# Pipeline reordering across the vector, scalar and tensor engines in the attention/routing slots, with the attention value build cut to two vector instructions

A Trainium2 kernel in raw Bass, reviewed for correctness before it was run.

## The reference

~~~python
import numpy as np
import jax
import jax.numpy as jnp
def _softmax(x, axis=-1):
    return jax.nn.softmax(x, axis=axis)
def _gelu(x):
    return jax.nn.gelu(x, approximate=True)
def _silu(x):
    return jax.nn.silu(x)
def _sigmoid(x):
    return jax.nn.sigmoid(x)
def _layernorm(x, axis=-1, eps=1e-05):
    m = jnp.mean(x, axis=axis, keepdims=True)
    v = jnp.var(x, axis=axis, keepdims=True)
    return (x - m) / jnp.sqrt(v + eps)
def _scatter_add(tgt, idx, src, axis=0):
    return tgt.at[idx].add(src)
def _segment_sum(src, seg, n):
    return jax.ops.segment_sum(src, seg, n)
kernel_name = 'mk_adj_ffn_d1_adj_r2_c212f1'
def setup_inputs(seed: int=0):
    np.random.seed(seed)
    _w = jnp.asarray
    def _rec_inputs():
        import jax
        import jax.numpy as jnp
        _gk = jax.random.key(seed)
        x = -0.0005207 + 1.001 * jax.random.normal(jax.random.fold_in(_gk, 1), (16, 512, 128), jnp.float32)
        _a = jax.random.bernoulli(jax.random.fold_in(_gk, 2), 0.00390625, (16, 512, 512))
        _a = jnp.logical_or(_a, jnp.swapaxes(_a, -1, -2))
        _a = jnp.logical_or(_a, jnp.eye(512, dtype=bool))
        adj = _a.astype(jnp.int32)
        return (x, adj)
    x, adj = _rec_inputs()
    def _L0_gnn_setup():
        import jax, jax.numpy as jnp
        import numpy as np
        B, N, F_IN, F_OUT, H = (8, 512, 128, 128, 4)
        HD = F_OUT // H
        NEG_SLOPE = 0.2
        key = jax.random.key(seed)
        k1, k2, k3 = jax.random.split(key, 3)
        x = jax.random.normal(k1, (B, N, F_IN), dtype=jnp.float32)
        adj = jnp.ones((B, N, N), dtype=jnp.int32)
        W = jax.random.normal(k2, (F_IN, F_OUT), dtype=jnp.float32) / np.sqrt(F_IN)
        a = jax.random.normal(k3, (H, 2 * HD), dtype=jnp.float32) * np.sqrt(2.0 / (H + 2 * HD))
        return {'x': x, 'adj': adj, 'W': W, 'a': a}
    _L0_gnn_all = _L0_gnn_setup()
    _L0_gnn_in = {k: v for k, v in _L0_gnn_all.items() if k in ('W', 'a')}
    del _L0_gnn_all
    def _L0_ffn_setup():
        import jax, jax.numpy as jnp
        import numpy as np
        B, S, D, H, E, K = (8, 4096, 128, 512, 8, 2)
        key = jax.random.key(seed)
        ks = jax.random.split(key, 7)
        s_in = 1.0 / np.sqrt(D)
        s_hid = 1.0 / np.sqrt(H)
        return {'x': jax.random.normal(ks[0], (B, S, D), dtype=jnp.float32), 'Wg': jax.random.uniform(ks[1], (E, D), jnp.float32, -s_in, s_in), 'bg': jax.random.uniform(ks[2], (E,), jnp.float32, -s_in, s_in), 'W1': jax.random.uniform(ks[3], (E, H, D), jnp.float32, -s_in, s_in), 'b1': jax.random.uniform(ks[4], (E, H), jnp.float32, -s_in, s_in), 'W2': jax.random.uniform(ks[5], (E, D, H), jnp.float32, -s_hid, s_hid), 'b2': jax.random.uniform(ks[6], (E, D), jnp.float32, -s_hid, s_hid)}
    _L0_ffn_all = _L0_ffn_setup()
    _L0_ffn_in = {k: v for k, v in _L0_ffn_all.items() if k in ('Wg', 'bg', 'W1', 'b1', 'W2', 'b2')}
    del _L0_ffn_all
    return {'x': x, 'adj': adj, 'L0_gnn_W': _L0_gnn_in['W'], 'L0_gnn_a': _L0_gnn_in['a'], 'L0_ffn_Wg': _L0_ffn_in['Wg'], 'L0_ffn_bg': _L0_ffn_in['bg'], 'L0_ffn_W1': _L0_ffn_in['W1'], 'L0_ffn_b1': _L0_ffn_in['b1'], 'L0_ffn_W2': _L0_ffn_in['W2'], 'L0_ffn_b2': _L0_ffn_in['b2']}
def reference(x, adj, L0_gnn_W, L0_gnn_a, L0_ffn_Wg, L0_ffn_bg, L0_ffn_W1, L0_ffn_b1, L0_ffn_W2, L0_ffn_b2):
    import jax
    import jax.numpy as jnp
    def _L0_gnn_ref(x, adj, W, a):
        import jax, jax.numpy as jnp
        import numpy as np
        B, N, F_IN, F_OUT, H = (8, 512, 128, 128, 4)
        HD = F_OUT // H
        NEG_SLOPE = 0.2
        Bq, Nq, _ = x.shape
        h = (x @ W).reshape(Bq, Nq, H, HD).transpose(0, 2, 1, 3)
        a1, a2 = (a[:, :HD], a[:, HD:])
        s1 = jnp.einsum('bhnd,hd->bhn', h, a1)
        s2 = jnp.einsum('bhmd,hd->bhm', h, a2)
        e = jax.nn.leaky_relu(s1[:, :, :, None] + s2[:, :, None, :], NEG_SLOPE)
        e = jnp.where(adj[:, None, :, :] == 0, -jnp.inf, e)
        attention = jax.nn.softmax(e, axis=-1)
        out = jnp.einsum('bhnm,bhmd->bhnd', attention, h)
        return out.transpose(0, 2, 1, 3).reshape(Bq, Nq, H * HD)
    def _L0_ffn_ref(x, Wg, bg, W1, b1, W2, b2):
        import jax, jax.numpy as jnp
        import numpy as np
        B, S, D, H, E, K = (8, 4096, 128, 512, 8, 2)
        gate_scores = jnp.einsum('bsd,ed->bse', x, Wg) + bg
        topk_scores, topk_idx = jax.lax.top_k(gate_scores, K)
        topk_probs = jax.nn.softmax(topk_scores, axis=-1)
        combine = jnp.sum(topk_probs[..., None] * jax.nn.one_hot(topk_idx, E, dtype=x.dtype), axis=-2)
        out = jnp.zeros_like(x)
        for e in range(E):
            h = jax.nn.relu(jnp.einsum('bsd,hd->bsh', x, W1[e]) + b1[e])
            y = jnp.einsum('bsh,dh->bsd', h, W2[e]) + b2[e]
            out = out + combine[..., e:e + 1] * y
        return out
    x = x + _L0_gnn_ref(_layernorm(x, axis=-1), adj, L0_gnn_W, L0_gnn_a)
    x = x + _L0_ffn_ref(_layernorm(x, axis=-1), L0_ffn_Wg, L0_ffn_bg, L0_ffn_W1, L0_ffn_b1, L0_ffn_W2, L0_ffn_b2)
    return x
_drawn_inputs = setup_inputs
def setup_inputs(seed=0):
    import zlib
    import numpy as np
    out = dict(_drawn_inputs(seed))
    spreads = {}
    factors = {'L0_ffn_b1': 4.41, 'L0_ffn_b2': 3.514}
    for name, (base, spread) in spreads.items():
        noise = np.random.default_rng([zlib.crc32(name.encode()), seed]).standard_normal(out[name].shape)
        drawn = base * np.exp(spread * noise) if base else spread * noise
        out[name] = jnp.asarray(drawn.astype(out[name].dtype))
    for name, factor in factors.items():
        out[name] = (out[name] * factor).astype(out[name].dtype)
    return out
~~~

## The kernel before

This version passed the check below.

Parts that the change does not touch are left out, as marked.

~~~python
from contextlib import ExitStack
import concourse.bass as bass
from concourse import mybir
ALU = mybir.AluOpType
ACT = mybir.ActivationFunctionType
AX = mybir.AxisListType
F32 = mybir.dt.float32
BF16 = mybir.dt.bfloat16
FP16 = mybir.dt.float16
I32 = mybir.dt.int32
P = 128
NB = 16
N = 512
D = 128
NT = N // P
H = 4
HD = D // H
E = 8
HID = 512
NC = HID // P
TOK = NB * N
TILES = TOK // P
EPS = 1e-5
SLOPE = 0.2
SHIFT = 60.0
VW = 2 * (HD + 1)
BLK = 256
BT = BLK // P
CAP = TOK + BLK
BLOCKS = 2 * TOK // BLK + E - 1
TAB = BLOCKS + 1
XS_ROWS = E * CAP + BLK
ROW = D + 2
XSCALE = 1024.0
C_ID, C_TRI, C_SEL, C_MASK, C_REV, C_BASE, C_TOK, C_IOTA, C_HALF, C_ONE = range(10)
_W = [P, P, H * P, H, E, E, TILES, TAB, NT, P]
_O = [sum(_W[:k]) for k in range(len(_W))]
NCONST = sum(_W)
# ... lines 39 to 64 left out
def ge(eng, sem, value):
    if isinstance(value, int) and value <= 0:
        return
    eng.wait_ge(sem, value)
def hold(eng, sem, value, turns):
    if isinstance(value, int) and value <= 0:
        return
    eng.wait_ge(sem, value)
    eng.sem_inc(turns, 1)
class Chain:
    def __init__(self, eng, sem, per, n):
        self.eng, self.sem, self.per, self.n, self.k = eng, sem, per, n, 0
# ... lines 77 to 79 left out
    def now(self):
        return self.n * self.per + self.k
    def wait(self):
        self.eng.wait_ge(self.sem, self.now())
    def after(self, k):
        self.eng.wait_ge(self.sem, self.n * self.per + k)
FAR = 1e30
ACT_HEADS = H - 1
FILLS = ACT_HEADS * NT
LN_STEPS, S_STEPS, MX_STEPS, ARG_STEPS, X_STEPS, ATT_STEPS, RT_STEPS = 8, 4, 2, 6, 4, 4, 24
RT_SEL, RT_DM = 13, 14
def build(nc, x, adj, W, a, Wg, bg, W1, b1, W2, b2, const, out):
    with ExitStack() as ctx:
        def sb(name, shape, dt=F32):
            return ctx.enter_context(nc.sbuf_tensor(name, shape, dt))
        def ps(name, shape, dt=F32):
            return ctx.enter_context(nc.psum_tensor(name, shape, dt))
        def sem(name):
            return ctx.enter_context(nc.semaphore(name))
        xs = nc.dram_tensor("expert_rows", [XS_ROWS, ROW], F32, kind="Internal").ap()
        ybuf = nc.dram_tensor("expert_out", [2 * TOK, D], F32, kind="Internal").ap()
# ... lines 101 to 115 left out
        G = sb("G", [P, 2, H, NT, N], BF16)
# ... lines 117 to 131 left out
        V = sb("V", [P, 2, 2, NT, H, VW])
        V3 = sb("V3", [P, 2, NT, H, VW], BF16)
        T = sb("T", [P, NT, H, 2, HD + 1])
# ... lines 135 to 147 left out
        OH = sb("OH", [P, 2, NT, E])
# ... lines 149 to 153 left out
        PR = sb("PR", [P, 2, TILES])
# ... lines 155 to 161 left out
        WT = sb("WT", [P, D])
# ... lines 163 to 197 left out
        TR = bank[4]
        HP = bank[5]
        MS = bank[7]
        AD = bank[4][:, :].bitcast(BF16).rearrange("p (a n) -> p a n", a=2)
# ... lines 202 to 226 left out
        S = {n: sem(n) for n in names.split()}
# ... lines 228 to 237 left out
        XSPLIT = 3 * NT
        SMALL = 8
        def slots(eng, body, last, first=-1):
            for s in range(first, 4):
                body(lambda k, s=s: Batch(s + k) if 0 <= s + k < NB else None)
# ... lines 243 to 245 left out
            for s in range(14, last + 1):
                body(lambda k, s=s: Batch(s + k) if 0 <= s + k < NB else None)
        def blocks(eng, body):
            for k in range(4):
                body(Batch(k))
# ... lines 251 to 253 left out
            for k in range(BLOCKS // 4 * 4, BLOCKS):
                body(Batch(k))
        def steps(eng, body):
            def fixed(s):
                return lambda k: Batch(s + k) if 0 <= s + k < BLOCKS else None
# ... lines 259 to 267 left out
        def _(sp):
            sp.dma_start(cst[:, :], const).then_inc(S["ld_const"], 16)
            sp.dma_start(Wr[:, :], W).then_inc(S["ld_small"], 16)
            for k in range(2):
                for h in range(H):
                    lo = HD * (1 - k)
                    sp.dma_start(acol[HD * h:HD * (h + 1), k:k + 1],
                                 a[h:h + 1, lo:lo + HD].rearrange("h d -> d h")).then_inc(S["ld_small"], 16)
            sp.dma_start(Wgr[:, :], Wg).then_inc(S["ld_small"], 16)
            sp.dma_start(b1r[:, :], b1.rearrange("e (c p) -> (e c) p", p=P)).then_inc(S["ld_small"], 16)
# ... lines 278 to 297 left out
            sp.wait_ge(S["pads_ready"], 16 * (E + 1))
            sp.wait_ge(scattered[0], 16 * 2 * NT * NB // 2)
            sp.wait_ge(scattered[1], 16 * 2 * NT * NB // 2)
            def load_rows(B):
                ge(sp, S["bt_ready"], B.n - 3)
# ... lines 303 to 321 left out
        def _(pool):
            def rstd(name, mv, rs, B, ready):
                hold(pool, ready, B.n * LN_STEPS + LN_STEPS, S["pool_turns"])
                c = Chain(pool, S[name], 2, B.n)
                c.did(pool.tensor_scalar(rs[:, :], mv[:, :, 1], 1.0, EPS, ALU.mult, ALU.add))
                hold(pool, S[name], c.now(), S["pool_turns"])
                c.did(pool.tensor_tensor(rs[:, :], rs[:, :], C(C_HALF), ALU.pow))
            def scatter(Z, js):
                if js[0] == 0:
                    hold(pool, S["rt_steps"], Z.n * RT_STEPS + RT_STEPS, S["pool_turns"])
                    hold(pool, S["hi_ready"], Z.n + 1, S["pool_turns"])
                    hold(pool, S["lo_ready"], Z.n + 1, S["pool_turns"])
                for j in js:
                    for k in range(2):
                        pool.indirect_dma_start(
                            xs, bass.IndirectOffsetOnAxis(ap=idx[:, Z.p, k, j:j + 1], axis=0),
                            rowt[:, Z.p, j, :], None).then_inc(scattered[Z.p], 16)
            def residual(R, half):
                ts = slice(2 * half, 2 * half + 2)
                hold(pool, S["t_steps"], R.n * NT + 2 * half + 2, S["pool_turns"])
                pool.tensor_tensor(T[:, ts, :, 0, :], T[:, ts, :, 0, :], T[:, ts, :, 1, :], ALU.add) \
                    .then_inc(S["sum_ready"], 1)
            def add(R, half):
                hold(pool, S["att_steps"], R.n * ATT_STEPS + 2 * half + 2, S["pool_turns"])
                xh = xr[:, bass.ds(R.n * NT + 2 * half, 2), :]
                pool.tensor_tensor(xh, xh, att[:, 2 * half:2 * half + 2, :], ALU.add).then_inc(S["x1_ready"], 1)
            def body(at):
                L, M, R, Q, Z = at(2), at(0), at(-1), at(-2), at(-3)
                if Q:
                    add(Q, 1)
                if Z:
                    scatter(Z, [0])
                if Q:
                    hold(pool, S["xn2_ready"], Q.n * NT, S["pool_turns"])
                    hold(pool, S["nb2_ready"], Q.n, S["pool_turns"])
                    rstd("rstd2", mv2, rs2, Q, S["ln2"])
                if M:
                    hold(pool, S["v_steps"], M.n * X_STEPS + X_STEPS, S["pool_turns"])
                    hold(pool, S["o_ready"], (M.n - 1) * NT, S["pool_turns"])
                    pool.tensor_tensor(V[:, M.p, 1].rearrange("p t h v -> p (t h v)"),
                                       V[:, M.p, 0].rearrange("p t h v -> p (t h v)"),
                                       Vhi[:, M.p, 0].rearrange("p t h v -> p (t h v)"), ALU.subtract) \
                        .then_inc(S["rest_ready"], 1)
                if Z:
                    scatter(Z, [1])
# ... lines 367 to 381 left out
            pool.dma_start(b2b[:, :, :].rearrange("p e d -> p (e d)"),
                           b2.rearrange("e d -> (e d)").partition_broadcast(P)).then_inc(S["small_ready"], 16)
            pool.dma_start(bgb[:, :], bg.partition_broadcast(P)).then_inc(S["small_ready"], 16)
            slots(pool, body, 18, -2)
            def send(B):
                hold(pool, S["bidx_steps"], B.n * 2 + 2, S["pool_turns"])
                hold(pool, S["y_ready"], B.n + 1, S["pool_turns"])
                for t in range(BT):
                    pool.indirect_dma_start(
                        ybuf, bass.IndirectOffsetOnAxis(ap=bidx[:, B.q, t:t + 1], axis=0),
                        ysb[:, B.q, t, :], None, bounds_check=2 * TOK - 1, oob_is_err=False) \
                        .then_inc(back[B.q], 16)
            blocks(pool, send)
        @block.scalar
        def _(act):
            act.wait_ge(S["scale_ready"], 1)
            for u in range(2 * E):
                act.wait_ge(S["w_pe"], u + 1)
                dst = W1h[:, 0, u, :] if u < E else W2h[:, 0, u - E, :, :].rearrange("p c d -> p (c d)")
                act.activation(dst, bank[u % 4][:, :], ACT.Copy,
                               scale=sc[:, 3:4] if u < E else sc[:, 7:8]).then_inc(S["w_act"], 1)
            def relu(M, ks):
                for k in ks:
                    h, mt = k // NT, k % NT
                    act.wait_ge(S["z_ready"], M.n * FILLS + k + 1)
                    if k == 0:
                        act.wait_ge(S["s_steps"], M.n * S_STEPS + S_STEPS)
                        ge(act, S["o_ready"], (M.n - 1) * NT)
                    act.activation(G[:, M.p, h, mt, :], zb[k % 2][:, :], ACT.Relu,
                                   bias=s2c[:, M.p, mt, h:h + 1]).then_inc(S["z_used"], 1)
            def normalise(dst, src, rs, nb, ready):
                for j in range(NT):
                    act.activation(dst[:, j, :], src[:, j, :], ACT.Identity, bias=nb[:, j:j + 1],
                                   scale=rs[:, j:j + 1]).then_inc(ready, 1)
            def body(at):
                F, M, Q = at(1), at(0), at(-2)
                if F:
                    act.wait_ge(S["nb1_ready"], F.n + 1)
                    ge(act, S["xT_ready"], F.n)
                    normalise(xn, xr[:, bass.ds(F.n * NT, NT), :], rs1, nb1, S["xn_ready"])
                if M:
                    relu(M, [0, 1])
                    act.wait_ge(S["arg_steps"], M.n * ARG_STEPS + ARG_STEPS)
                    ge(act, S["t_steps"], (M.n - 1) * NT)
                    act.activation(Ex[:, M.p], arg[:, :, :, :], ACT.Exp).then_inc(S["exp_ready"], 1)
                if F:
                    act.wait_ge(S["xT_ready"], F.n + 1)
                    ge(act, S["h_ready"], F.n)
                    act.activation(xnT[:, :], TR[:, :], ACT.Copy).then_inc(S["xnT_ready"], 1)
                if M:
                    relu(M, [2, 3])
                if Q:
                    act.wait_ge(S["nb2_ready"], Q.n + 1)
# ... lines 435 to 437 left out
                if M:
                    relu(M, [4])
                if Q:
                    act.wait_ge(S["x2T_ready"], Q.n + 1)
                    ge(act, S["gate_ready"], Q.n)
                    act.activation(xn2T[:, :], TR[:, :], ACT.Copy).then_inc(S["xn2T_ready"], 1)
                if M:
                    relu(M, [5])
                if F:
                    act.wait_ge(S["sT_ready"], F.n + 1)
                    ge(act, S["z_ready"], (F.n - 1) * FILLS)
                    ge(act, S["bc_ready"], F.n - 1)
                    ge(act, S["mx_steps"], (F.n - 1) * MX_STEPS)
                    act.activation(rows[:, F.p, :], rowp, ACT.Copy).then_inc(S["rows_ready"], 1)
                if M:
                    relu(M, [6])
                if Q:
                    act.wait_ge(S["xn2_ready"], Q.n * NT + NT)
# ... lines 456 to 458 left out
                for g in range(2):
                    if M:
                        relu(M, [7 + g])
                    if F:
                        act.wait_ge(S["awayT_ready"], F.n * 2 + g + 1)
                        if g == 0:
                            ge(act, S["z_ready"], (F.n - 1) * FILLS)
                            ge(act, S["gh_ready"], (F.n - 1) * NT)
                            ge(act, S["adjn_ready"], F.n - 1)
                        act.activation(thr[:, F.p, 2 * g:2 * g + 2, :], AD[:, :, 0:N], ACT.Copy) \
                           .then_inc(S["thr_ready"], 1)
                if M:
                    relu(M, [9, 10])
                if Q:
                    act.wait_ge(S["rt_steps"], Q.n * RT_STEPS + RT_DM)
                    act.activation(ed[:, :], dm[:, :], ACT.Exp).then_inc(S["ed_ready"], 1)
                if M:
                    relu(M, [11])
            slots(act, body, 17)
            def hidden(at):
                X, U = at(2), at(1)
                if X:
                    act.wait_ge(S["bt_ready"], X.n + 1)
                    ge(act, S["up_ready"], (X.n - 1) * NC)
                    act.activation(xt[:, X.p], XTp[X.p], ACT.Copy).then_inc(S["xt_ready"], 1)
                if U:
                    ge(act, S["split_steps"], (U.n - 1) * 2)
                    ex = act.value_load(tab[0:1, 1, bass.ds(U.n, 1)], min_val=0, max_val=E - 1)
# ... lines 487 to 503 left out
        def _(dve):
# ... lines 505 to 557 left out
            for u in range(2 * E):
# ... lines 559 to 561 left out
                dve.scalar_tensor_tensor(part[1], bank[u % 4][:, :], sc[:, 3:4] if u < E else sc[:, 7:8],
                                         part[0], ALU.mult, ALU.subtract).then_inc(S["w_dve"], 1)
            def stats(c, src, bs, mv, js):
                for j in js:
# ... lines 566 to 569 left out
            def shift(nb, mv, rs, rstd_ready, nb_ready, used, B):
                dve.wait_ge(rstd_ready, B.n * 2 + 2)
                ge(dve, used, B.n * NT)
                dve.scalar_tensor_tensor(nb[:, :], mv[:, :, 0], -1.0, rs[:, :], ALU.mult, ALU.mult).then_inc(nb_ready, 1)
            def mask(M, mt):
                dve.wait_ge(S["bc_ready"], M.n + 1)
                if mt == 0:
                    dve.wait_ge(S["thr_ready"], M.n * 2 + 2)
                    dve.wait_ge(S["s_steps"], M.n * S_STEPS + S_STEPS)
                    ge(dve, S["o_ready"], (M.n - 1) * NT)
                dve.scalar_tensor_tensor(G[:, M.p, H - 1, mt, :], hb[:, :], s2c[:, M.p, mt, H - 1:H],
                                         thr[:, M.p, mt, :], ALU.add, ALU.is_gt).then_inc(S["gh_ready"], 1)
            def binary(M, h):
                dve.wait_ge(S["z_used"], M.n * FILLS + (h + 1) * NT)
                g = G[:, M.p, h].rearrange("p t n -> p (t n)")
                dve.tensor_scalar(g, g, 0.0, None, ALU.is_gt).then_inc(S["g_ready"], 1)
            def scaled_sums(R, nt):
                dve.wait_ge(S["o_ready"], R.n * NT + nt + 1)
                if nt == 0:
                    dve.wait_ge(S["exp_ready"], R.n + 1)
                ge(dve, S["sum_ready"], R.n * 2 - 1 + nt // 2)
                ge(dve, S["att_steps"], R.n * ATT_STEPS)
# ... lines 592 to 594 left out
            def attention(R, half):
# ... lines 596 to 602 left out
                c.did(dve.tensor_tensor(
                    att[:, ts, :].rearrange("p t (h d) -> p t h d", d=HD), T[:, ts, :, 0, 0:HD],
                    rec[:, ts, :].unsqueeze(3).to_broadcast([P, 2, H, HD]), ALU.mult))
            def stats2(B, js):
                c = Chain(dve, S["ln2"], LN_STEPS, B.n)
                c.k = 2 * js[0]
                stats(c, xr[:, bass.ds(B.n * NT, NT), :], bs2, mv2, js)
            rev = C(C_REV).unsqueeze(1).to_broadcast([P, NT, E])
            def body(at):
                L, F, M, R, Q, Z = at(2), at(1), at(0), at(-1), at(-2), at(-3)
                if M:
                    ac = Chain(dve, S["arg_steps"], ARG_STEPS, M.n)
                    dve.wait_ge(S["S_ready"], M.n + 1)
                    ge(dve, S["exp_ready"], M.n)
                    Sb = Sp.unsqueeze(1).to_broadcast([P, NT, H])
                    s2, s1 = s3[:, :, 0, 0:H], s3[:, :, 0, H:2 * H]
                    ac.did(dve.scalar_tensor_tensor(arg[:, 0], s2, SHIFT, Sb, ALU.add, ALU.subtract))
                    ac.did(dve.tensor_tensor(zt[:, :, :], s1, Sb, ALU.add))
                    ac.wait()
                    ac.did(dve.scalar_tensor_tensor(Mt[:, :, :], zt[:, :, :], SLOPE, zt[:, :, :], ALU.mult, ALU.max))
                    ac.did(dve.tensor_scalar(arg[:, 1], arg[:, 0], SLOPE, (1 - SLOPE) * SHIFT, ALU.mult, ALU.add))
                    ac.after(3)
                    ac.did(dve.tensor_tensor(arg[:, 2], zt[:, :, :], Mt[:, :, :], ALU.subtract))
                    ac.did(dve.scalar_tensor_tensor(arg[:, 3], zt[:, :, :], SLOPE, Mt[:, :, :], ALU.mult, ALU.subtract))
                if Q:
                    attention(Q, 1)
                if Z:
                    rt = Chain(dve, S["rt_steps"], RT_STEPS, Z.n)
                    rt.k = RT_DM
                    dve.wait_ge(S["ed_ready"], Z.n + 1)
                    rt.did(dve.tensor_scalar(den[:, :], ed[:, :], 1.0, None, ALU.add))
                    dve.wait_ge(S["rank_ready"], Z.n + 1)
                    rt.did(dve.tensor_tensor(pos[:, :, :], rkp, carry[:, :].unsqueeze(1).to_broadcast([P, NT, E]),
                                             ALU.add))
                    rt.after(RT_DM + 1)
                    rt.did(dve.reciprocal(PR[:, 0, bass.ds(Z.n * NT, NT)], den[:, :]))
                    rt.after(RT_DM + 2)
                    rt.did(dve.tensor_tensor(carry[:, :], totp, carry[:, :], ALU.add))
                    rt.did(dve.tensor_tensor(prod[:, :, :, :], OH[:, :, :, :],
                                             pos[:, :, :].unsqueeze(1).to_broadcast([P, 2, NT, E]), ALU.mult))
                    rt.after(RT_DM + 3)
                    rt.did(dve.tensor_tensor(PR[:, 1, bass.ds(Z.n * NT, NT)], ed[:, :],
                                             PR[:, 0, bass.ds(Z.n * NT, NT)], ALU.mult))
                    rt.after(RT_DM + 5)
                    rt.did(dve.tensor_reduce(slotf[:, :, :], prod[:, :, :, :], AX.X, ALU.add))
                    ge(dve, scattered[Z.p], Z.h * 16 * 2 * NT)
                    rt.did(dve.tensor_copy(rowt[:, Z.p, :, D + 1], v01[:, 0, :]))
                    rt.did(dve.tensor_copy(rowt[:, Z.p, :, D], C(C_TOK)[:, bass.ds(Z.n * NT, NT)]))
                    rt.after(RT_DM + 7)
                    rt.did(dve.tensor_copy(idx[:, Z.p], slotf[:, :, :]))
                    assert rt.k == RT_STEPS
                if M:
                    mask(M, 0)
                    vc = Chain(dve, S["v_steps"], X_STEPS, M.n)
                    dve.wait_ge(S["exp_ready"], M.n + 1)
                    ge(dve, S["rest_ready"], M.n - 1)
                    h3 = HP[:, :].rearrange("p (g d) -> p g d", d=HD)
                    Vg = V[:, M.p, 0].rearrange("p t h v -> p (t h) v")
                    eB = Ex[:, M.p, 0].rearrange("p t h -> p (t h)")
                    eD = Ex[:, M.p, 1].rearrange("p t h -> p (t h)")
                    vc.did(dve.tensor_tensor(Vg[:, :, 0:HD], h3, eB.unsqueeze(2).to_broadcast([P, NT * H, HD]), ALU.mult))
                    vc.did(dve.scalar_tensor_tensor(Vg[:, :, HD + 1:2 * HD + 1], h3, -1.0,
                                                    eD.unsqueeze(2).to_broadcast([P, NT * H, HD]), ALU.mult, ALU.mult))
                    vc.did(dve.tensor_copy(Vg[:, :, HD], eB))
                    vc.did(dve.tensor_scalar(Vg[:, :, 2 * HD + 1], eD, -1.0, None, ALU.mult))
                if Q:
                    rt = Chain(dve, S["rt_steps"], RT_STEPS, Q.n)
                    dve.wait_ge(S["x1_ready"], Q.n * 2 + 2)
                    stats2(Q, [2, 3])
                if F:
                    dve.wait_ge(ld_adj[F.p], F.h * 16 + 16)
                    ge(dve, S["awayT_ready"], F.n * 2)
                    dve.tensor_scalar(away[:, :, :], adji[:, F.p], 0.0, FAR, ALU.is_equal, ALU.mult) \
                       .then_inc(S["adj_cast"], 1)
                if Q:
                    shift(nb2, mv2, rs2, S["rstd2"], S["nb2_ready"], S["xn2_ready"], Q)
                if M:
                    dve.wait_ge(S["thr_ready"], M.n * 2 + 2)
                    ge(dve, S["o_ready"], (M.n - 1) * NT)
                    dve.tensor_scalar(adjn[:, M.p], thr[:, M.p], 1.0, -1.0, ALU.is_lt, ALU.mult) \
                       .then_inc(S["adjn_ready"], 1)
                    mask(M, 1)
                if R:
                    scaled_sums(R, 0)
                if F:
                    st = Chain(dve, S["s_steps"], S_STEPS, F.n)
                    dve.wait_ge(S["h_ready"], F.n + 1)
                    ge(dve, S["sT_ready"], F.n)
# ... lines 691 to 693 left out
                    st.after(1)
                    st.did(dve.tensor_tensor(s3[:, :, 1, :], s3[:, :, 0, :], s3hi[:, :, 0, :], ALU.subtract))
                    st.wait()
                    st.did(dve.tensor_tensor(s3[:, :, 2, :], s3[:, :, 1, :], s3hi[:, :, 1, :], ALU.subtract))
                if M:
                    binary(M, 0)
                    mask(M, 2)
                    mask(M, 3)
                if R:
                    scaled_sums(R, 1)
                if Q:
                    dve.wait_ge(S["gate_ready"], Q.n + 1)
                    rt.did(dve.tensor_tensor(g8[:, :, :], gp, bgb[:, :].unsqueeze(1).to_broadcast([P, NT, E]), ALU.add))
                if F:
                    mc = Chain(dve, S["mx_steps"], MX_STEPS, F.n)
                    dve.wait_ge(S["rows_ready"], F.n + 1)
                    mc.did(dve.tensor_reduce(mx[:, :], rows[0:H, F.p, :], AX.X, ALU.max))
                if Q:
                    rt.wait()
                    rt.did(dve.tensor_reduce(m01[:, 0, :], g8[:, :, :], AX.X, ALU.max))
                if M:
                    dve.wait_ge(S["rest_ready"], M.n + 1)
                    dve.tensor_tensor(V3[:, M.p].rearrange("p t h v -> p (t h v)"),
                                      V[:, M.p, 1].rearrange("p t h v -> p (t h v)"),
                                      Vhi[:, M.p, 1].rearrange("p t h v -> p (t h v)"), ALU.subtract) \
                       .then_inc(S["part3_ready"], 1)
                if Q:
                    rt.wait()
                    rt.did(dve.tensor_tensor(eq[:, :, :], g8[:, :, :], m01[:, 0, :].unsqueeze(2).to_broadcast([P, NT, E]),
                                             ALU.is_equal))
                if F:
# ... lines 725 to 777 left out
                if R:
                    dve.wait_ge(S["x1_ready"], R.n * 2 + 1)
                    if Q:
                        dve.wait_ge(S["nb2_ready"], Q.n + 1)
                    stats2(R, [0, 1])
                if Q:
                    rt.wait()
                    rt.did(dve.tensor_tensor(OH[:, 1], rev, v01[:, 1, :].unsqueeze(2).to_broadcast([P, NT, E]),
                                             ALU.is_equal))
                    rt.wait()
                    ge(dve, S["rank_ready"], Q.n)
                    rt.did(dve.tensor_tensor(sel[:, :, :], OH[:, 0], OH[:, 1], ALU.add))
                    assert rt.k == RT_SEL
                    ge(dve, S["ed_ready"], Q.n)
                    rt.did(dve.tensor_tensor(dm[:, :], m01[:, 1, :], m01[:, 0, :], ALU.subtract))
                    assert rt.k == RT_DM
                if R:
                    scaled_sums(R, 3)
                if M:
                    binary(M, 2)
            dve.wait_ge(S["small_ready"], 32)
            slots(dve, body, 18, -2)
            t = Chain(dve, S["tab_steps"], 0, 0)
            dve.wait_ge(S["rt_steps"], NB * RT_STEPS)
            def step(ins):
                t.did(ins)
                t.wait()
            step(dve.tensor_copy(cnti[:, 0, :], carry[:, :]))
            step(dve.tensor_tensor(cnt[:, 0, :], carry[:, :], C(C_BASE), ALU.subtract))
            step(dve.tensor_scalar(cnti[:, 1, :], cnt[:, 0, :], float(BLK - 1), None, ALU.add))
            step(dve.tensor_scalar(cnti[:, 1, :], cnti[:, 1, :], BLK.bit_length() - 1, None, ALU.arith_shift_right))
            step(dve.tensor_copy(cnt[:, 1, :], cnti[:, 1, :]))
            cur = 1
            for d in (1, 2, 4):
                step(dve.tensor_copy(cnt[:, cur + 1, 0:d], cnt[:, cur, 0:d]))
                step(dve.tensor_tensor(cnt[:, cur + 1, d:E], cnt[:, cur, d:E], cnt[:, cur, 0:E - d], ALU.add))
                cur += 1
            ends = cnt[:, cur, :].unsqueeze(1).to_broadcast([P, TAB, E])
            io = C(C_IOTA).unsqueeze(2).to_broadcast([P, TAB, E])
            step(dve.tensor_tensor(cube[:, :, :], io, ends, ALU.is_ge))
            step(dve.tensor_reduce(tf[:, 0, :], cube[:, :, :], AX.X, ALU.add))
            step(dve.tensor_tensor(cube[:, :, :], cube[:, :, :], ends, ALU.mult))
            step(dve.tensor_reduce(tf[:, 1, :], cube[:, :, :], AX.X, ALU.max))
            step(dve.tensor_tensor(tf[:, 2, :], C(C_IOTA), tf[:, 1, :], ALU.subtract))
            step(dve.tensor_scalar(tf[:, 3, :], tf[:, 0, :], float(CAP), None, ALU.mult))
            step(dve.scalar_tensor_tensor(tf[:, 4, :], tf[:, 2, :], float(BLK), tf[:, 3, :], ALU.mult, ALU.add))
# ... lines 824 to 834 left out
            def work(at):
                X, U, Y = at(2), at(1), at(0)
# ... lines 837 to 846 left out
                if Y:
# ... lines 848 to 850 left out
                    dve.scalar_tensor_tensor(ysb[:, Y.q], Yp[Y.p], sc[:, 11:12],
                                             b2b[:, bass.ds(ex, 1), :].to_broadcast([P, BT, D]),
                                             ALU.mult, ALU.add).then_inc(S["y_ready"], 1)
            steps(dve, work)
            def final(n, q, k):
                dve.wait_ge(ld_y[k], q * 32 + 32)
                for j in range(NT):
                    xt1 = xr[:, bass.ds(n * NT + j, 1), :].rearrange("p a d -> p (a d)")
                    dve.scalar_tensor_tensor(xt1, yin[:, k, 0, j, :], PR[:, 0, bass.ds(n * NT + j, 1)], xt1,
                                             ALU.mult, ALU.add).then_inc(S["o1_steps"], 1)
                for j in range(NT):
                    xt1 = xr[:, bass.ds(n * NT + j, 1), :].rearrange("p a d -> p (a d)")
                    dve.wait_ge(S["o1_steps"], n * NT + j + 1)
                    dve.scalar_tensor_tensor(yin[:, k, 1, j, :], yin[:, k, 1, j, :], PR[:, 1, bass.ds(n * NT + j, 1)],
                                             xt1, ALU.mult, ALU.add).then_inc(S["final_ready"], 1)
            with dve.Fori(0, 4) as q:
                for k in range(4):
                    final(q * 4 + k, q, k)
        @block.tensor
        def _(pe):
# ... lines 871 to 893 left out
            def broadcast(M):
                pe.wait_ge(S["rows_ready"], M.n + 1)
                ge(pe, S["gh_ready"], M.n * NT)
                mm(hb[:, :], selb[:, (H - 1) * P:H * P], rows[:, M.p, :], start=True, stop=True) \
# ... lines 898 to 932 left out
            def transpose_rows(F, M):
                if F:
                    pe.wait_ge(S["xn_ready"], F.n * NT + NT)
                    if M:
                        pe.wait_ge(S["arg_steps"], M.n * ARG_STEPS + 2)
                    for j in range(NT):
                        last = pe.transpose(TR[:, j * P:(j + 1) * P], xn[:, j, :], ident)
# ... lines 940 to 945 left out
                    for j in range(NT):
                        last = pe.transpose(TR[:, j * P:(j + 1) * P], xn2[:, j, :], ident)
                    last.then_inc(S["x2T_ready"], 1)
            def products(F, Z, M):
                if F:
                    pe.wait_ge(S["xnT_ready"], F.n + 1)
                    if M:
                        pe.wait_ge(S["v_steps"], M.n * X_STEPS + X_STEPS)
                    if Z:
                        pe.wait_ge(S["rt_steps"], Z.n * RT_STEPS + RT_STEPS)
                    for j in range(NT):
                        mm(HP[:, j * P:(j + 1) * P], xnT[:, j * P:(j + 1) * P], Wr[:, :], start=True, stop=True)
                        last = mm(s12p[:, j, :], xnT[:, j * P:(j + 1) * P], Wa[:, :], start=True, stop=True)
                    last.then_inc(S["h_ready"], 1)
            def gate(Q):
                if Q:
                    pe.wait_ge(S["xn2T_ready"], Q.n + 1)
                    for j in range(NT):
                        last = mm(gp[:, j, :], xn2T[:, j * P:(j + 1) * P], WgT[:, :], start=True, stop=True)
                    last.then_inc(S["gate_ready"], 1)
            def transpose_s(F):
                if F:
                    pe.wait_ge(S["s_steps"], F.n * S_STEPS + S_STEPS)
                    for j in range(NT):
                        last = pe.transpose(rowp[:, j * P:(j + 1) * P],
                                            s3hi[:, j].rearrange("p q c -> p (q c)"), identb[:, :])
                    last.then_inc(S["sT_ready"], 1)
            def largest(F):
                if F:
                    pe.wait_ge(S["mx_steps"], F.n * MX_STEPS + MX_STEPS)
                    pe.wait_ge(S["thr_ready"], F.n * 2 + 2)
                    mm(Sp, C(C_ONE, H), diag[:, :], start=True, stop=True).then_inc(S["S_ready"], 1)
            def transpose_away(F, Q, g):
                if F:
                    if g == 0:
                        pe.wait_ge(S["adj_cast"], F.n + 1)
                        pe.wait_ge(S["xnT_ready"], F.n + 1)
                        if Q:
                            pe.wait_ge(S["rt_steps"], Q.n * RT_STEPS + 1)
                    else:
                        pe.wait_ge(S["thr_ready"], F.n * 2 + 1)
                    for mt in (2 * g, 2 * g + 1):
                        for nt in range(NT):
                            last = pe.transpose(AD[:, mt % 2, nt * P:(nt + 1) * P],
                                                away[:, nt, mt * P:(mt + 1) * P], identb[:, :])
                    last.then_inc(S["awayT_ready"], 1)
            def ranks(Q, F):
                if Q:
                    pe.wait_ge(S["rt_steps"], Q.n * RT_STEPS + RT_SEL)
                    if F:
                        pe.wait_ge(S["rows_ready"], F.n + 1)
                    mm(rkp, trib[:, :], sel[:, :, :], start=True, stop=False, skip_group_check=True)
                    for j in range(NT - 1):
                        mm(rkp[:, j + 1:NT, :], onesb[:, :], sel[:, j:j + 1, :].to_broadcast([P, NT - 1 - j, E]),
                           start=False, stop=(j == NT - 2), skip_group_check=True)
                    for j in range(NT):
                        last = mm(totp, onesb[:, :], sel[:, j, :], start=(j == 0), stop=(j == NT - 1),
                                  skip_group_check=True)
                    last.then_inc(S["rank_ready"], 1)
            def body(at):
                F, M, R, Q, Z = at(1), at(0), at(-1), at(-2), at(-3)
                if M:
                    broadcast(M)
                k = 0
                for nt in range(NT):
                    for part in range(H + 1):
                        if M and part % 2 == 0:
                            fill(M, k)
                            k += 1
                        if R:
                            sums(R, nt, part)
                        done = nt * (H + 1) + part
                        if done == 2:
                            transpose_rows(F, M)
                        if done == 6:
                            products(F, Z, M)
                        if done == 7:
                            transpose_rows2(F, Q)
                        if done == 9:
                            transpose_s(F)
                        if done == 10:
                            gate(Q)
                        if done == 12:
                            transpose_away(F, Q, 0)
                        if done == 14:
                            transpose_away(F, Q, 1)
                        if done == 16:
                            largest(F)
                        if done == 19:
                            ranks(Q, F)
            slots(pe, body, 17)
            def layers(at):
                X, U, Y = at(2), at(1), at(0)
                if X:
                    pe.wait_ge(ld_rows[X.q], X.f * 16 + 16)
                    ge(pe, S["xt_ready"], X.n - 1)
                    xv = xb[:, X.q, :, 0:D].bitcast(FP16).rearrange("p t (q d) -> p t q d", q=2)
                    for q in range(2):
                        for t in range(BT):
                            last = pe.transpose(XTp[X.p][:, q, t * P:(t + 1) * P], xv[:, t, q, :], identh[:, :])
# ... lines 1046 to 1070 left out
_INS = ["x", "adj", "L0_gnn_W", "L0_gnn_a", "L0_ffn_Wg", "L0_ffn_bg", "L0_ffn_W1", "L0_ffn_b1", "L0_ffn_W2", "L0_ffn_b2"]
def kernel(**inputs):
# ... lines 1073 to 1077 left out
    for name in _INS:
        arr = np.ascontiguousarray(inputs[name])
        arrays[f"in_{name}"] = arr
        args.append(nc.dram_tensor(f"in_{name}", arr.shape, mybir.dt.from_np(arr.dtype), kind="ExternalInput").ap())
    arrays["in_const"] = constants(np)
    args.append(nc.dram_tensor("in_const", (P, NCONST), F32, kind="ExternalInput").ap())
    args.append(nc.dram_tensor("out_0", (NB, N, D), F32, kind="ExternalOutput").ap())
# ... lines 1085 to 1088 left out
~~~

## The change

The change shortens the vector engine's critical path in each pipeline slot. The two weighted halves of `V` are built by one broadcast multiply and one copy, and the minus sign moves into the Pool engine's `residual`, which now subtracts. The last head's `binary`, the routing exponential and the `ranks` matmuls slide to the start of the following slot. Mask, statistics and values are issued ahead of the routing tail, and the tensor engine waits only for the routing steps that read PSUM.

~~~diff
--- before.py
+++ after.py
@@ -85,9 +85,9 @@
         self.eng.wait_ge(self.sem, self.n * self.per + k)
 FAR = 1e30
 ACT_HEADS = H - 1
 FILLS = ACT_HEADS * NT
-LN_STEPS, S_STEPS, MX_STEPS, ARG_STEPS, X_STEPS, ATT_STEPS, RT_STEPS = 8, 4, 2, 6, 4, 4, 24
+LN_STEPS, S_STEPS, MX_STEPS, ARG_STEPS, X_STEPS, ATT_STEPS, RT_STEPS = 8, 4, 2, 6, 2, 4, 24
 RT_SEL, RT_DM = 13, 14
 def build(nc, x, adj, W, a, Wg, bg, W1, b1, W2, b2, const, out):
     with ExitStack() as ctx:
         def sb(name, shape, dt=F32):
@@ -338,9 +338,9 @@
                             rowt[:, Z.p, j, :], None).then_inc(scattered[Z.p], 16)
             def residual(R, half):
                 ts = slice(2 * half, 2 * half + 2)
                 hold(pool, S["t_steps"], R.n * NT + 2 * half + 2, S["pool_turns"])
-                pool.tensor_tensor(T[:, ts, :, 0, :], T[:, ts, :, 0, :], T[:, ts, :, 1, :], ALU.add) \
+                pool.tensor_tensor(T[:, ts, :, 0, :], T[:, ts, :, 0, :], T[:, ts, :, 1, :], ALU.subtract) \
                     .then_inc(S["sum_ready"], 1)
             def add(R, half):
                 hold(pool, S["att_steps"], R.n * ATT_STEPS + 2 * half + 2, S["pool_turns"])
                 xh = xr[:, bass.ds(R.n * NT + 2 * half, 2), :]
@@ -413,13 +413,16 @@
                 for j in range(NT):
                     act.activation(dst[:, j, :], src[:, j, :], ACT.Identity, bias=nb[:, j:j + 1],
                                    scale=rs[:, j:j + 1]).then_inc(ready, 1)
             def body(at):
-                F, M, Q = at(1), at(0), at(-2)
+                F, M, Q, Z = at(1), at(0), at(-2), at(-3)
                 if F:
                     act.wait_ge(S["nb1_ready"], F.n + 1)
                     ge(act, S["xT_ready"], F.n)
                     normalise(xn, xr[:, bass.ds(F.n * NT, NT), :], rs1, nb1, S["xn_ready"])
+                if Z:
+                    act.wait_ge(S["rt_steps"], Z.n * RT_STEPS + RT_DM)
+                    act.activation(ed[:, :], dm[:, :], ACT.Exp).then_inc(S["ed_ready"], 1)
                 if M:
                     relu(M, [0, 1])
                     act.wait_ge(S["arg_steps"], M.n * ARG_STEPS + ARG_STEPS)
                     ge(act, S["t_steps"], (M.n - 1) * NT)
@@ -467,15 +470,10 @@
                             ge(act, S["adjn_ready"], F.n - 1)
                         act.activation(thr[:, F.p, 2 * g:2 * g + 2, :], AD[:, :, 0:N], ACT.Copy) \
                            .then_inc(S["thr_ready"], 1)
                 if M:
-                    relu(M, [9, 10])
-                if Q:
-                    act.wait_ge(S["rt_steps"], Q.n * RT_STEPS + RT_DM)
-                    act.activation(ed[:, :], dm[:, :], ACT.Exp).then_inc(S["ed_ready"], 1)
-                if M:
-                    relu(M, [11])
-            slots(act, body, 17)
+                    relu(M, [9, 10, 11])
+            slots(act, body, 18)
             def hidden(at):
                 X, U = at(2), at(1)
                 if X:
                     act.wait_ge(S["bt_ready"], X.n + 1)
@@ -623,10 +621,27 @@
                     ac.did(dve.tensor_scalar(arg[:, 1], arg[:, 0], SLOPE, (1 - SLOPE) * SHIFT, ALU.mult, ALU.add))
                     ac.after(3)
                     ac.did(dve.tensor_tensor(arg[:, 2], zt[:, :, :], Mt[:, :, :], ALU.subtract))
                     ac.did(dve.scalar_tensor_tensor(arg[:, 3], zt[:, :, :], SLOPE, Mt[:, :, :], ALU.mult, ALU.subtract))
+                if R:
+                    binary(R, 2)
                 if Q:
                     attention(Q, 1)
+                if M:
+                    mask(M, 0)
+                if Q:
+                    dve.wait_ge(S["x1_ready"], Q.n * 2 + 2)
+                    stats2(Q, [2, 3])
+                if M:
+                    vc = Chain(dve, S["v_steps"], X_STEPS, M.n)
+                    dve.wait_ge(S["exp_ready"], M.n + 1)
+                    ge(dve, S["rest_ready"], M.n - 1)
+                    h3 = HP[:, :].rearrange("p (g d) -> p g d", d=HD)
+                    Vg = V[:, M.p, 0].rearrange("p t h (q v) -> p (t h) q v", q=2)
+                    e = Ex[:, M.p, 0:2].rearrange("p q t h -> p (t h) q")
+                    vc.did(dve.tensor_tensor(Vg[:, :, :, 0:HD], h3.unsqueeze(2).to_broadcast([P, NT * H, 2, HD]),
+                                             e.unsqueeze(3).to_broadcast([P, NT * H, 2, HD]), ALU.mult))
+                    vc.did(dve.tensor_copy(Vg[:, :, :, HD], e))
                 if Z:
                     rt = Chain(dve, S["rt_steps"], RT_STEPS, Z.n)
                     rt.k = RT_DM
                     dve.wait_ge(S["ed_ready"], Z.n + 1)
@@ -650,26 +665,8 @@
                     rt.did(dve.tensor_copy(rowt[:, Z.p, :, D], C(C_TOK)[:, bass.ds(Z.n * NT, NT)]))
                     rt.after(RT_DM + 7)
                     rt.did(dve.tensor_copy(idx[:, Z.p], slotf[:, :, :]))
                     assert rt.k == RT_STEPS
-                if M:
-                    mask(M, 0)
-                    vc = Chain(dve, S["v_steps"], X_STEPS, M.n)
-                    dve.wait_ge(S["exp_ready"], M.n + 1)
-                    ge(dve, S["rest_ready"], M.n - 1)
-                    h3 = HP[:, :].rearrange("p (g d) -> p g d", d=HD)
-                    Vg = V[:, M.p, 0].rearrange("p t h v -> p (t h) v")
-                    eB = Ex[:, M.p, 0].rearrange("p t h -> p (t h)")
-                    eD = Ex[:, M.p, 1].rearrange("p t h -> p (t h)")
-                    vc.did(dve.tensor_tensor(Vg[:, :, 0:HD], h3, eB.unsqueeze(2).to_broadcast([P, NT * H, HD]), ALU.mult))
-                    vc.did(dve.scalar_tensor_tensor(Vg[:, :, HD + 1:2 * HD + 1], h3, -1.0,
-                                                    eD.unsqueeze(2).to_broadcast([P, NT * H, HD]), ALU.mult, ALU.mult))
-                    vc.did(dve.tensor_copy(Vg[:, :, HD], eB))
-                    vc.did(dve.tensor_scalar(Vg[:, :, 2 * HD + 1], eD, -1.0, None, ALU.mult))
-                if Q:
-                    rt = Chain(dve, S["rt_steps"], RT_STEPS, Q.n)
-                    dve.wait_ge(S["x1_ready"], Q.n * 2 + 2)
-                    stats2(Q, [2, 3])
                 if F:
                     dve.wait_ge(ld_adj[F.p], F.h * 16 + 16)
                     ge(dve, S["awayT_ready"], F.n * 2)
                     dve.tensor_scalar(away[:, :, :], adji[:, F.p], 0.0, FAR, ALU.is_equal, ALU.mult) \
@@ -701,8 +698,9 @@
                     mask(M, 3)
                 if R:
                     scaled_sums(R, 1)
                 if Q:
+                    rt = Chain(dve, S["rt_steps"], RT_STEPS, Q.n)
                     dve.wait_ge(S["gate_ready"], Q.n + 1)
                     rt.did(dve.tensor_tensor(g8[:, :, :], gp, bgb[:, :].unsqueeze(1).to_broadcast([P, NT, E]), ALU.add))
                 if F:
                     mc = Chain(dve, S["mx_steps"], MX_STEPS, F.n)
@@ -792,10 +790,8 @@
                     rt.did(dve.tensor_tensor(dm[:, :], m01[:, 1, :], m01[:, 0, :], ALU.subtract))
                     assert rt.k == RT_DM
                 if R:
                     scaled_sums(R, 3)
-                if M:
-                    binary(M, 2)
             dve.wait_ge(S["small_ready"], 32)
             slots(dve, body, 18, -2)
             t = Chain(dve, S["tab_steps"], 0, 0)
             dve.wait_ge(S["rt_steps"], NB * RT_STEPS)
@@ -951,9 +947,9 @@
                     pe.wait_ge(S["xnT_ready"], F.n + 1)
                     if M:
                         pe.wait_ge(S["v_steps"], M.n * X_STEPS + X_STEPS)
                     if Z:
-                        pe.wait_ge(S["rt_steps"], Z.n * RT_STEPS + RT_STEPS)
+                        pe.wait_ge(S["rt_steps"], Z.n * RT_STEPS + RT_DM + 4)
                     for j in range(NT):
                         mm(HP[:, j * P:(j + 1) * P], xnT[:, j * P:(j + 1) * P], Wr[:, :], start=True, stop=True)
                         last = mm(s12p[:, j, :], xnT[:, j * P:(j + 1) * P], Wa[:, :], start=True, stop=True)
                     last.then_inc(S["h_ready"], 1)
@@ -988,13 +984,12 @@
                         for nt in range(NT):
                             last = pe.transpose(AD[:, mt % 2, nt * P:(nt + 1) * P],
                                                 away[:, nt, mt * P:(mt + 1) * P], identb[:, :])
                     last.then_inc(S["awayT_ready"], 1)
-            def ranks(Q, F):
-                if Q:
-                    pe.wait_ge(S["rt_steps"], Q.n * RT_STEPS + RT_SEL)
-                    if F:
-                        pe.wait_ge(S["rows_ready"], F.n + 1)
+            def ranks(Z):
+                if Z:
+                    pe.wait_ge(S["rt_steps"], Z.n * RT_STEPS + RT_SEL)
+                    pe.wait_ge(S["rows_ready"], min(Z.n + 4, NB) if isinstance(Z.n, int) else Z.n + 4)
                     mm(rkp, trib[:, :], sel[:, :, :], start=True, stop=False, skip_group_check=True)
                     for j in range(NT - 1):
                         mm(rkp[:, j + 1:NT, :], onesb[:, :], sel[:, j:j + 1, :].to_broadcast([P, NT - 1 - j, E]),
                            start=False, stop=(j == NT - 2), skip_group_check=True)
@@ -1014,8 +1009,10 @@
                             k += 1
                         if R:
                             sums(R, nt, part)
                         done = nt * (H + 1) + part
+                        if done == 1:
+                            ranks(Z)
                         if done == 2:
                             transpose_rows(F, M)
                         if done == 6:
                             products(F, Z, M)
@@ -1030,11 +1027,9 @@
                         if done == 14:
                             transpose_away(F, Q, 1)
                         if done == 16:
                             largest(F)
-                        if done == 19:
-                            ranks(Q, F)
-            slots(pe, body, 17)
+            slots(pe, body, 18)
             def layers(at):
                 X, U, Y = at(2), at(1), at(0)
                 if X:
                     pe.wait_ge(ld_rows[X.q], X.f * 16 + 16)
~~~

## The check

The check is the build for the chip, then a run in the instruction-level simulator with its race detector on. The run must end, and the outputs must be finite and agree with the reference within bounds. The ways it can end:

A. it passes
B. a data race: two accesses to the same memory (SBUF, PSUM or DRAM) that nothing orders, a PSUM bank conflict among them
C. a semaphore race: a wait that different increments can meet, or an increment or clear that is not ordered with a wait and can change what the wait sees
D. deadlock or hang: instructions wait on each other for ever, whether the build finds the cycle, the simulator stops, or the run times out
E. NaN or inf turns up in an output or on the way
F. wrong values: finite, but they differ from the reference by more than the check allows
G. a read of memory that was never written or still holds another tile's data, or an access out of bounds
H. the build refuses the kernel: no space, an operand or instruction that the hardware rules do not allow, or a check of the builder such as low-precision accumulation
I. the chip stops the program with an error

## The review, before the run

**Sign of the second half.** The second half of `V` was -eD·h and is now +eD·h, its last column included. `G` and `adjn` enter linearly, so T[...,1,:] flips sign as a whole. `ALU.subtract` in `residual` computes in0 - in1 and restores the sum, denominator column included. The later remainders of `V` are symmetric in sign. Safe.

**Shapes of the new multiply.** With 16 (t h) groups, the free strides are:
- output: [66,16][33,2][1,32]
- `h3`: [32,16][0,2][1,32]
- `e`: [1,16][16,2][0,32]

That is three free dimensions each, which fits the three 3-D patterns the Trainium skill (DVE scalar operands page) gives for `tensor_tensor`. Only `h3` is in PSUM. The copy into column HD is [P,16,2] on both sides.

**v_steps.** Two `vc.did` calls match `X_STEPS = 2`. The visible waits, in Pool and in `products`, use the symbol.

**binary(R, 2).** `g_ready` still rises in the order head 0, 1, 2 per batch. The wait for `z_used` R·12+12 is met by the previous slot's `relu(M, [9, 10, 11])`. Before it the vector engine needs only `S_ready` and `exp_ready` from the previous slot, so `sums(R, 0, 4)` on the tensor engine cannot form a cycle with it. It still runs before the F block reuses buffers of that parity.

**V and mask before the routing tail.** The old order also gave these instructions the earlier `rank_ready` wait. They do not need it. `mask(M, 0)` waits `o_ready` (M-1)·NT, which covers batch M-2's reads of `G` and `V`. `rest_ready` M-1 covers Pool's reads.

**ranks(Z).** The wait for SEL covers the write of `sel` and every earlier batch's reads of `rkp` and `totp`. The `rows_ready` value Z+4 equals the previous slot's F+1. At s=3, Z=0 needs 4, and slot 2 had F=3. At s=16, min(17,16)=16. Symbolic slots 4 to 13 reach at most 14.

**products.** From `RT_DM`, the steps are den 15, pos 16 (`rkp`), reciprocal 17, carry 18 (`totp`). `RT_DM + 4` = 18 is the last PSUM read, so the shorter wait suffices.

**ed, dm, sel.** The scalar engine's wait for Z·24+14 implies all reads of `ed` for Z-1 are over. `ge(dve, S["ed_ready"], Q.n)` and `ge(dve, S["rank_ready"], Q.n)` still protect `dm` and `sel`.

**Routing chain.** `rt` for Q is created after Z's block, just before `g8`, so the name does not clash and `rt_steps` still rises in batch order.

**Deadlock.** In slot s the vector engine needs fills 0 and 1 (done 0 and 2) for `exp_ready`, and `ranks` (done 1) for `rank_ready`. `products` (done 6) then needs `v_steps` and step 18. Pool runs `add(Q, 1)` before `scatter(Z, [0])`, so `stats2` gets `x1_ready` without the routing tail. `rstd` follows the scatter, and the vector engine reaches `shift` after the tail. No cycle found.

**Ends.** Scalar and tensor engines now run to slot 18, where Z=15, giving 16 `ed_ready` and 16 `rank_ready`. The vector engine already ran to 18.

**Least trusted place.** The PSUM bank of `Sp` is not shown. `ranks` at done 1 now precedes the `arg_steps` wait in `transpose_rows`. If `Sp` shared a bank with `rkp`, the vector engine's read of `Sp` could meet a tensor write, which the Trainium skill (PSUM page) says collides even at disjoint columns. The waits point to bank 4 instead. `largest` waits for `thr_ready`, the reads of `AD`, and `transpose_rows`, which writes `TR`, waits for the reads of `Sp`. The `gp` wait before `AD` is written fits the same layout. `rkp` goes with `rowp` and `s12p`, whose reads `rows_ready` and `s_steps` cover. The old `ranks` was also unordered with the next slot's `Sp` read and passed.

Chances: A 86%, B 5%, C 1%, D 3%, E 0.5%, F 2%, G 0.5%, H 1.5%, I 0.5%.

Forecast: A

## The result

The version passed the check.

## Which parts matter

Each of these was run through the same check:

- the change without its part at lines 417 to 422 (from `F, M, Q = at(1), at(0), at(-2)`) of the kernel before: deadlocked ("DeadlockException: Deadlock detected! / simulate(): machine quiescent with 50 timeline(s) still parked — deadlock: /   core 0 I-10191: parked on SemWait { wait: SyncWait { sync_type: semaphore, id: 134, ant_name: Some("adj_cast"), wait_mode: sem_ge_reg, wait_value: None, wait_reg: Some("SP_tmp_77") }, receive_overhead_ns: 0 }")
- the change without its part at lines 471 to 629 (from `relu(M, [9, 10])`) of the kernel before: deadlocked ("DeadlockException: Deadlock detected! / simulate(): machine quiescent with 51 timeline(s) still parked — deadlock: /   core 0 I-10055: parked on SemWait { wait: SyncWait { sync_type: semaphore, id: 134, ant_name: Some("adj_cast"), wait_mode: sem_ge_reg, wait_value: None, wait_reg: Some("SP_tmp_77") }, receive_overhead_ns: 0 }")
- the change without its part at lines 992 to 1036 (from `def ranks(Q, F):`) of the kernel before: passed the check

## Why

**What the partial runs decide.** Two of the three fail because a producer is removed, not because an ordering is altered.

Without the part from line 417, the scalar engine issues no `ed` activation at all, because the old one is deleted by another part. In code order, the vector engine's slot 3 meets `dve.wait_ge(S["ed_ready"], Z.n + 1)` for Z=0 before the F block that ends in `.then_inc(S["adj_cast"], 1)`. `ed_ready` stays 0, so `adj_cast` stops at 4 (F = 0 to 3). The printed `adj_cast` waiter is a consequence; its instruction is in lines left out.

Without the part from line 471, the inserted `binary(R, 2)`, `mask(M, 0)`, `stats2` and `V` build are all missing, while their old copies stay deleted. Nothing increments `v_steps`. By the visible lines, in slot 0 the tensor engine's `products` waits for `v_steps` 2. The vector engine casts `adj_cast` to 2 and then waits in its later F block for `h_ready` 2, which `products` would raise.

Without the `ranks` part (from line 992), the kernel passes. The old `ranks(Q, F)` at done 19 works with the moved exponential and the shorter `products` wait, so moving `ranks` is not needed for correctness.

**Why the whole holds.**

- `HP`: the V multiply reads it, and `products` rewrites it after `pe.wait_ge(S["v_steps"], M.n * X_STEPS + X_STEPS)`. Two `vc.did` calls match `X_STEPS = 2`. With 4 left in place, slot 0 would wait for 4 against 2 increments and hang (not run).
- Sign: the second half of `V` loses its minus, denominator column included, and `residual` now uses `ALU.subtract`. Keeping `ALU.add` would give wrong sums (not run).
- `rkp`, `totp`: after `RT_DM` = 14, `den` is 15, `pos` (reads `rkp`) 16, the reciprocal 17, `carry` (reads `totp`) 18. `RT_DM + 4` = 18 covers both. A value of 17 would leave the `totp` read uncovered; whether that matters depends on bank assignments left out (not run).
- `ranks(Z)`: `rows_ready` gets 16 increments. Z=13 would ask for 17 without `min(Z.n + 4, NB)`, and the tensor engine would stop in slot 16 (not run). The value Z+4 equals the old F+1 for the same batch where F exists (Z up to 12).
- Drain: Z=15 falls in slot 18. With `slots(act, body, 17)` kept, `ed_ready` would end at 15 against a wait for 16 (not run). The same count applies to `rank_ready` once `ranks` takes Z.
- `binary(R, 2)`: it waits `z_used` R·12+12, met by the scalar engine's `relu` of fill 11 in the previous slot. `G` of that parity is refilled for batch R+2 behind `ge(act, S["o_ready"], (M.n - 1) * NT)` and the same wait in `mask`.
- The exponential on the scalar engine now precedes `relu(M, [0, 1])`. It waits for step 14 of Z, which the vector engine issues in the previous slot's Q work, so no loop through the current slot forms.

**Not settled.** No run isolates the sign, `X_STEPS`, the step-18 wait or the `min`. Most bank assignments, those of `Sp`, `rkp` and `totp` among them, are left out; beyond what the waits suggest, the passing runs under the race detector are the evidence for them. Nothing shown measures speed.

## On a chip

The Trainium skill's PSUM page says two engines on one bank and quadrant at the same time raise an error on the chip and can give wrong data. The moved `ranks`, the shorter `products` wait and the moved vector reads were run for this only in the simulator with its race detector, and no chip run is shown.

## The review in hindsight

The forecast was right. What decided it was counting the routing steps to 18, capping `rows_ready` at 16, extending the drain to slot 18, and following code order on the vector, Pool and tensor engines to "No cycle found."

The least trusted place, the bank of `Sp` against the early `ranks`, did not fail. The change passed both with the early `ranks` and with the old one.

One link in the deadlock argument was left unstated. The exponential now stands ahead of `relu(M, [0, 1])` on the scalar engine, and so ahead of everything that needs the slot's own increment of `exp_ready`. The review covered its buffer reuse but did not say that step 14 of Z is issued in the previous slot's Q work. `rt.did(dve.tensor_tensor(dm[:, :], ...` in the Q block shows it, so the conclusion stands.

## What to carry to other kernels

When work moves in a pipeline, check that every wait keeps its increments and that the drain count still reaches the last batch: two partial versions here hung because a semaphore lost every increment. The first parked wait a deadlock report prints may be far downstream, so find the earliest wait in code order whose increment no instruction issues. When a wait is shortened to a step number, count the steps and find the last read it must cover.
